# A change to a kernel

A Trainium2 kernel in raw Bass. Each change is traced through the code before it is run; then its result is given, and at the end why.

## The inputs

From the reference program:

~~~python
kernel_name = 'mk_gnn_preln_d2_gnn_r32_90ac50'
~~~

The reference program's inputs, by name, type and shape:

~~~text
x: float32 [3125, 128]
src: int32 [50000]
dst: int32 [50000]
L0_gnn_W1: float32 [256, 256]
L0_gnn_b1: float32 [256]
L0_gnn_W2: float32 [512, 128]
L0_gnn_b2: float32 [128]
L1_gnn_W_l0: float32 [256, 128]
L1_gnn_b_l0: float32 [256]
L1_gnn_W_r0: float32 [256, 128]
L1_gnn_W_l1: float32 [256, 256]
L1_gnn_b_l1: float32 [256]
L1_gnn_W_r1: float32 [256, 256]
L1_gnn_W_lin1: float32 [256, 256]
L1_gnn_b_lin1: float32 [256]
L1_gnn_W_lin2: float32 [128, 256]
L1_gnn_b_lin2: float32 [128]
~~~

## The kernel

This version passes the check below. Parts that the changes do not touch are left out, as marked.

~~~python
from contextlib import ExitStack
import concourse.bass as bass
from concourse import mybir
F32 = mybir.dt.float32
F16 = mybir.dt.float16
I32 = mybir.dt.int32
ALU = mybir.AluOpType
ACT = mybir.ActivationFunctionType
AX = mybir.AxisListType.X
ds = bass.ds
N = 3125
E = 50000
D = 128
H = 256
P = 125
S = N // P
ER = 125
EC = E // ER
WD = 5
NWIN = N // WD
KEY = 128
WKEY = WD * S * KEY
CAP = 128
GW = 4
QG = NWIN // P
DIV_M, DIV_S = 4195, 19
C = 500
NFULL = N // C
NCH = NFULL + 1
BANK = 512
NW = 14
HALVES = {True: ((0, 2), (2, 4)), False: ((0, 1),)}
LN_SCALE = 4096.0
# ... lines 34 to 39 stand in the diff
def width(full):
    return C if full else N - NFULL * C
def sage_program(nc, x, src, dst, W1, b1, W2, b2, Wl0, bl0, Wr0, Wl1, bl1, Wr1, Wa, ba, Wb, bb, out):
    ctx = ExitStack()
    with ctx:
        def sb(name, cols, dt=F32):
            return ctx.enter_context(nc.sbuf_tensor(name, [128, cols], dt))
        sems = {}
        def sem(name):
            if name not in sems:
                sems[name] = ctx.enter_context(nc.semaphore(name))
            return sems[name]
        def over(t, at, cols, dt):
            n = cols * (2 if dt == F16 else 4) // 2
            v = t[:, at // 2:at // 2 + n]
            return v if dt == F16 else v.bitcast(dt)
        key_d = nc.dram_tensor("key_d", [E + ER * 2], F32, kind="Internal").ap()
# ... lines 57 to 60 left out
        hs_d1 = nc.dram_tensor("hs_d1", [N, 2 * D], F16, kind="Internal").ap()
        hs_d2 = nc.dram_tensor("hs_d2", [N, 2 * D], F16, kind="Internal").ap()
        hs_d3 = nc.dram_tensor("hs_d3", [N, 2 * D], F16, kind="Internal").ap()
        hs_d4 = nc.dram_tensor("hs_d4", [N, 2 * H], F16, kind="Internal").ap()
        adj = sb("adj", S * N + 1, F16)
        hs_a = sb("hs_a", S * 2 * D, F16)
        hs_b = sb("hs_b", S * 2 * H, F16)
        wts = sb("wts", 1024)
        invc = sb("invc", C)
        aggT = sb("aggT", 2 * C)
        actT = sb("actT", 2 * C)
        zT = sb("zT", C)
        identf = sb("identf", 128)
        identh = sb("identh", 128, F16)
        st = sb("st", 24)
        iota = sb("iota", P * GW, F16)
        col = sb("col", 40)
        ps = ctx.enter_context(nc.psum_tensor("ps", [128, 8 * BANK], F32))
        def bank(i, cols=BANK, rows=128):
            return ps[0:rows, i * BANK:i * BANK + cols]
        b1c, b2c, bl0c, bl1c, bac, bbc = (col[:, 0:2], col[:, 2:3], col[:, 3:5], col[:, 5:7], col[:, 7:9], col[:, 9:10])
        s3, is3, b3s = col[:, 10:12], col[:, 12:14], col[:, 14:16]
# ... lines 83 to 89 stand in the diff
        bndz = col[:, 26:27]
        mhalf = col[:, 28:32]
        o = [0]
        def lay(cols, dt):
            at = o[0]
            o[0] += (cols * (2 if dt == F16 else 4) + 63) // 64 * 64
            return over(adj, at, cols, dt)
# ... lines 97 to 117 stand in the diff
        iota5 = lay(C, F16)[0:ER]
        zeros = lay(C, F16)[0:ER]
        onesh = lay(128, F16)[0:ER]
        oh = lay(C, F16)[0:ER]
# ... lines 122 to 127 stand in the diff
        by_window = lambda t: t.rearrange("p (v w) -> p v w", w=GW)
        ohp = [by_window(over(hs_b, up + 2560 + 1024 * i, P * GW, F16)) for i in range(4)]
        ohn = [by_window(over(hs_b, up + 6656 + 1024 * i, P * GW, F16)) for i in range(4)]
        iota4 = by_window(iota)
        selfT = over(hs_b, up + 10752, C, F32)
        xin, yc, sqb, x1b = (over(hs_b, up + 2048 * i, 4 * D, F32)[0:P] for i in range(4))
        selfc = over(hs_b, up + 8192, C, F32)
        bns = over(hs_b, up + 10240, 4 * 6, F32)[0:P]
        mv = over(hs_b, up + 10368, 4 * 2, F32)[0:P]
        w4 = over(hs_a, 0, 1792, F32)
        x1in = over(hs_a, 7168, 4 * D, F32)[0:P]
        outb = over(hs_a, 9216, 4 * D, F32)[0:P]
        w1v = wts[:, 0:512].rearrange("p (k o) -> p k o", k=2)
        w2v = wts[:, 512:1024].rearrange("p (k o) -> p k o", k=4)
        ha = hs_a[0:P]
# ... lines 143 to 150 stand in the diff
            return v[:, :, part, :]
        class Link:
            def __init__(self, eng, name, base=0):
                self.eng, self.sem, self.base, self.n = eng, sem(name), base, 0
            def __call__(self, ins):
                self.n += 1
                ins.then_inc(self.sem, 1)
                self.eng.wait_ge(self.sem, self.base + self.n)
        def wait_past(eng, name, value):
            if not isinstance(value, int) or value > 0:
                eng.wait_ge(sem(name), value)
        def chunks(eng, emit):
            emit(0, True)
# ... lines 164 to 195 stand in the diff
            lk(last)
            if in_loop:
                lk.eng.sem_inc(sem(p + "stats_seen"), 1)
            for t in range(T):
                last = nc.vector.bn_aggr(mean_var[:, 2 * t:2 * t + 2], stats[:, 6 * t:6 * t + 6])
            lk(last)
            mv2 = tiles(mean_var[:, 0:2 * T], 2)
            nc.vector.tensor_scalar(out_v, mv2[:, :, 1], 1e-5, LN_SCALE ** -2, ALU.add, ALU.mult).then_inc(sem(p + "var"), 1)
            nc.vector.tensor_tensor(tiles(XC[:, 0:T * D], D), tiles(X[:, 0:T * D], D),
                                    mv2[:, :, 0:1].to_broadcast([P, T, D]), ALU.subtract).then_inc(sem(p + "centred"), 1)
        block = ctx.enter_context(nc.Block())
        h0v = ha.rearrange("p (t k d) -> p t k d", k=2, d=D)
        WN = {"l0": (0, 1, 2), "r0": (256, 1, 2), "l1": (512, 2, 2), "r1": (1024, 2, 2), "a": (1536, 2, 2), "b": (2048, 2, 1)}
        def sp_layers(sp, slow):
            if not slow:
                sp.wait_ge(sem("inverse"), 1)
                with nc.allow_non_contiguous_dma(reason="runs of 5 inverse degrees"):
                    sp.dma_start(inv_d.rearrange("(g q j) -> q g j", q=P, j=WD),
                                 deg.rearrange("q (g j) -> q g j", j=WD)).then_inc(sem("inv_out"), 16)
            else:
                def store_inv(c, full):
                    sp.wait_ge(sem("sd_inv"), c + 1)
                    sp.dma_start(inv_d[ds(c * C, width(full))].rearrange("(o e) -> o e", o=1),
                                 invc[0:1, 0:width(full)]).then_inc(sem("inv_out"), 16)
                    sp.wait_ge(sem("inv_out"), 16 * c + 16)
                    sp.sem_inc(sem("inv_out_seen"), 1)
                chunks(sp, store_inv)
            ninv = NCH if slow else 1
            sp.wait_ge(sem("inv_out"), 16 * ninv)
# ... lines 225 to 237 left out
            sp.wait_ge(sem("n_low"), 1)
# ... lines 239 to 249 left out
            sp.dma_start(wts[:, 0:512], wt_d[:, 0:512]).then_inc(sem("w0_in"), 16)
# ... lines 251 to 255 left out
            def load_x(c, full):
                sp.dma_start(tiles(xin[:, 0:width(full) // P * D], D),
                             x[ds(c * C, width(full)), :].rearrange("(t p) d -> p t d", p=P)).then_inc(sem("p2_x"), 16)
# ... lines 259 to 261 left out
            def step2(c, full, nxt):
# ... lines 263 to 270 left out
                sp.dma_start(x1_d[ds(c * C, width(full)), :].rearrange("(t p) d -> p t d", p=P),
                             tiles(x1b[:, 0:width(full) // P * D], D)).then_inc(sem("p2_x1_out"), 16)
# ... lines 273 to 294 left out
            def step4(c, full, nxt):
# ... lines 296 to 299 left out
                sp.dma_start(out[ds(c * C, width(full)), :].rearrange("(t p) d -> p t d", p=P),
                             tiles(outb[:, 0:width(full) // P * D], D)).then_inc(sem("p4_out"), 16)
# ... lines 302 to 305 left out
        def branch(eng, layers):
            eng.wait_ge(sem("flag"), 1)
# ... lines 308 to 312 left out
        def pool_layers(pool, slow):
# ... lines 314 to 318 left out
            def gathers(ph, hd, w, c):
                with pool.Fori(0, EC) as j:
                    u = c * EC + j
                    pool.wait_ge(sem(f"p{ph}_edge"), 2 * u + 2)
                    pool.sem_inc(sem(f"p{ph}_edge_seen"), 1)
                    pool.indirect_dma_start(gbuf[:, 0:2 * w], None, hd,
                                            bass.IndirectOffsetOnAxis(idx, 0)).then_inc(sem(f"p{ph}_gathered"), 16)
# ... lines 326 to 336 left out
            def rstd2(c, full):
                nt = width(full) // P
                pool.wait_ge(sem("p2_var"), c + 1)
                nc.gpsimd.tensor_tensor(st[0:P, 16:16 + nt], st[0:P, 12:12 + nt], mhalf[0:P, 0:nt], ALU.pow).then_inc(sem("p2_rstd"), 1)
# ... lines 341 to 344 left out
        def dve_slow(dve, ph, c):
            with dve.Fori(0, EC) as j:
# ... lines 347 to 349 left out
                nc.vector.tensor_scalar(oh, iota5, dstrel[:, ds(j, 1)], None, ALU.is_equal).then_inc(sem(f"p{ph}_edge"), 1)
            dve.wait_ge(sem(f"p{ph}_edge"), 2 * EC * (c + 1))
            Link(dve, f"dve_slow{ph}", c)(nc.vector.tensor_scalar(dstrel, dstrel, float(-C), None, ALU.add))
        def pe_slow(pe, ph, c, full, accs, w):
# ... lines 354 to 356 left out
            with pe.Fori(0, EC) as j:
                u = c * EC + j
# ... lines 359 to 369 left out
        def dve_layers(dve, slow):
            if slow:
                dve.wait_ge(sem("slow_consts"), 3)
                dve.sem_inc(sem("p0_edge_used"), 1)
                Link(dve, "dve_s0")(nc.vector.tensor_copy(dstrel, dstf))
                def degrees(c, full):
                    n = width(full)
                    lk = Link(dve, "dve_s1", c)
                    dve_slow(dve, 0, c)
                    dve.wait_ge(sem("p0_agg"), c + 1)
                    wait_past(dve, "inv_out", 16 * c)
                    lk(nc.vector.tensor_scalar(invc[:, 0:n], bank(2, n), 1.0, None, ALU.max))
                    nc.vector.reciprocal(invc[:, 0:n], invc[:, 0:n]).then_inc(sem("sd_inv"), 1)
                chunks(dve, degrees)
            def slow_reset(ph):
                if slow:
                    dve.sem_inc(sem(f"p{ph}_edge_used"), 1)
                    Link(dve, f"dve_s{ph + 1}")(nc.vector.tensor_copy(dstrel, dstf))
            def group(g, slot, full, wait):
# ... lines 389 to 391 left out
                for oh, key in ((ohp[slot], kp), (ohn[slot], kn)):
                    last = nc.vector.tensor_tensor(oh[:, :, 0:nw], iota4[:, :, 0:nw],
                                                   key[:, ds(win, nw)].unsqueeze(1).to_broadcast([128, P, nw]), ALU.is_equal)
# ... lines 395 to 398 left out
                    group(c * S + i, i - 1, full, c * S + i - 3)
            def build_rest(c, full):
                group(c * S + 3, 2, full, c * S)
                with dve.Fori(0, (S - 4) // 3) as h:
# ... lines 403 to 408 stand in the diff
                dve.wait_ge(sem("p1_agg"), c + 1)
                wait_past(dve, "p1_h1", 2 * c)
                nc.vector.tensor_tensor(aggT[:, 0:n], bank(2, n), invc[:, 0:n], ALU.mult).then_inc(sem("p1_agg_out"), 1)
            def self_out(c, full):
# ... lines 413 to 415 left out
                nc.vector.tensor_scalar(selfT[:, 0:n], bank(7, n), b2c, None, ALU.add).then_inc(sem("p1_self"), 1)
            def low(c, full):
                nt = width(full) // P
                dve.wait_ge(sem("p1_high"), c + 1)
                nc.vector.tensor_tensor(hs_write(hbz, c, full, 1, D), tiles(bank(3, nt * D, P), D),
                                        hs_write(hbz, c, full, 0, D), ALU.subtract).then_inc(sem("p1_low"), 1)
            def slow1(c, full):
# ... lines 423 to 425 left out
                low(c, full)
            def step1(c, full, nxt, first=False, second=False):
                if nxt is not None:
                    build_first(c + 1, nxt)
                if not first:
                    agg_out(c - 1, True)
                    if not second:
                        low(c - 2, True)
# ... lines 434 to 436 left out
                    self_out(c - 1, True)
            slow_reset(1)
            if slow:
                chunks(dve, slow1)
# ... lines 441 to 446 stand in the diff
                    step1(c, True, True)
                step1(NFULL - 1, True, False)
                step1(NFULL, False, None)
                agg_out(NFULL, False)
                low(NFULL - 1, True)
                self_out(NFULL, False)
                low(NFULL, False)
            slow_reset(2)
            dve.wait_ge(sem("p1_self_out"), 16 * NCH)
            def step2(c, full):
                n = width(full)
                nt = n // P
                lk = Link(dve, "dve2", 3 * c)
                if slow:
                    dve_slow(dve, 2, c)
                o2 = aggT[:, 0:n]
# ... lines 463 to 465 left out
                nc.vector.scalar_tensor_tensor(o2, ps[:, ds(c * BANK, n)], izs, invc[:, 0:n], ALU.mult, ALU.mult).then_inc(sem("p2_agg_out"), 1)
                dve.wait_ge(sem("p2_agg_out"), c + 1)
                dve.wait_ge(sem("p2_self"), 16 * c + 16)
                nc.vector.tensor_tensor(o2, o2, selfc[:, 0:n], ALU.add).then_inc(sem("p2_sum"), 1)
                bc = lambda a: a.unsqueeze(2).to_broadcast([P, nt, D])
                v = lambda t: tiles(t[:, 0:nt * D], D)
                m, sm, ls = st[0:P, 0:nt], st[0:P, 4:4 + nt], st[0:P, 8:8 + nt]
                y = tiles(bank(7, nt * D, P), D)
                dve.wait_ge(sem("p2_turned"), c + 1)
                lk(nc.vector.tensor_reduce(m, y, AX, ALU.max))
                nc.vector.tensor_tensor(v(yc), y, bc(m), ALU.subtract).then_inc(sem("p2_shifted"), 1)
# ... lines 477 to 479 left out
                nc.vector.tensor_tensor(v(x1b), v(xin), v(yc), ALU.add).then_inc(sem("p2_x_used"), 1)
                dve.wait_ge(sem("p2_exp"), c + 1)
                nc.vector.tensor_reduce(sm, v(sqb), AX, ALU.add).then_inc(sem("p2_expsum"), 1)
                dve.wait_ge(sem("p2_lse"), c + 1)
                dve.wait_ge(sem("p2_x_used"), c + 1)
                nc.vector.tensor_tensor(v(x1b), v(x1b), bc(ls), ALU.subtract).then_inc(sem("p2_x1"), 1)
                dve.wait_ge(sem("p2_x1"), c + 1)
                dve.sem_inc(sem("p2_x1_seen"), 1)
                ln_stats(lk, x1b, yc, nt, bns, mv, st[0:P, 12:12 + nt], "p2_", in_loop=True)
                dve.wait_ge(sem("p2_high"), c + 1)
                nc.vector.tensor_tensor(hs_write(ha, c, full, 1, D), v(sqb), hs_write(ha, c, full, 0, D),
                                        ALU.subtract).then_inc(sem("p2_low"), 1)
# ... lines 492 to 494 left out
            def step3(c, full):
# ... lines 496 to 502 left out
                nc.vector.tensor_tensor(aggT[:, 0:n], bank(2, n), invc[:, 0:n], ALU.mult).then_inc(sem("p3_agg_out"), 1)
                for k, (t0, t1) in enumerate(HALVES[full]):
                    dve.wait_ge(sem("p3_high"), 2 * c + k + 1)
                    nc.vector.tensor_tensor(hs_write(hbz, c, full, 1, H)[:, t0:t1], tiles(bank(6 + k, (t1 - t0) * H, P), H),
                                            hs_write(hbz, c, full, 0, H)[:, t0:t1], ALU.subtract).then_inc(sem("p3_low"), 1)
            chunks(dve, step3)
            slow_reset(4)
            def step4(c, full):
# ... lines 511 to 516 left out
                for h in range(2):
                    dve.wait_ge(sem("p4_agg"), 2 * c + h + 1)
                    nc.vector.tensor_tensor(aggT[:, h * C:h * C + n], bank(h, n), invc[:, 0:n], ALU.mult).then_inc(sem("p4_agg_out"), 1)
# ... lines 520 to 522 left out
                nc.vector.tensor_tensor(outb[:, 0:nt * D], bank(3, nt * D, P), x1in[:, 0:nt * D], ALU.add).then_inc(sem("p4_sum"), 1)
            chunks(dve, step4)
        def act_layers(act, slow):
            def build(c, full, a, b):
                nd = C // S if full else WD
                def group(g, k):
                    act.wait_ge(sem("counted"), g + 1)
                    at = g * (C // S) if full else NFULL * C + (g - NFULL * S) * WD
                    v = adj[0:P, 0:S * N].rearrange("p (t n) -> p t n", n=N)
                    nc.scalar.activation(v[:, :, ds(at, nd)], bank(k, nd * S, P).rearrange("p (d t) -> p t d", t=S),
                                         ACT.Copy).then_inc(sem("evicted"), 1)
# ... lines 534 to 538 left out
            def h0_turned(c, full):
# ... lines 540 to 542 left out
                nc.scalar.activation(aggT[:, C:C + n], bank(6, n), ACT.Copy).then_inc(sem("p1_h0T"), 1)
            def relu(c, full):
                n = width(full)
                wait_past(act, "p1_selfs", c)
                for m in range(2):
                    act.wait_ge(sem("p1_h1"), 2 * c + m + 1)
                    nc.scalar.activation(actT[:, m * C:m * C + n], bank(4 + m, n), ACT.Relu, bias=b1c[:, m:m + 1]).then_inc(sem("p1_relu"), 1)
            def z_out(c, full):
# ... lines 551 to 553 left out
                nc.scalar.activation(zT[:, 0:n], bank(6, n), ACT.Identity, scale=zs).then_inc(sem("p1_zT"), 1)
            def high(c, full):
                nt = width(full) // P
                act.wait_ge(sem("p1_turned"), c + 1)
                nc.scalar.activation(hs_write(hbz, c, full, 0, D), tiles(bank(3, nt * D, P), D), ACT.Copy).then_inc(sem("p1_high"), 1)
            def whole(c, full):
                for part in (h0_turned, relu, z_out, high):
                    part(c, full)
            def step1(c, full, nxt, first=False, second=False):
                if not first:
                    h0_turned(c - 1, True)
                    if not second:
                        high(c - 2, True)
                for part, a, b in ((relu, 0, CUT1), (z_out, CUT1, CUT2), (None, CUT2, S - 1)):
                    if nxt is not None:
                        build(c + 1, nxt, a, b)
                    if part and not first:
                        part(c - 1, True)
# ... lines 572 to 583 stand in the diff
                step1(NFULL - 1, True, False)
                step1(NFULL, False, None)
                high(NFULL - 1, True)
                whole(NFULL, False)
            def step2(c, full):
# ... lines 589 to 596 left out
                for t in range(nt):
                    last = nc.scalar.activation(sqb[:, t * D:(t + 1) * D], yc[:, t * D:(t + 1) * D], ACT.Relu,
                                                scale=st[0:P, 16 + t:17 + t])
                last.then_inc(sem("p2_relu"), 1)
                act.wait_ge(sem("p2_relu"), c + 1)
                nc.scalar.activation(hs_write(ha, c, full, 0, D), tiles(v(sqb), D), ACT.Copy).then_inc(sem("p2_high"), 1)
            chunks(act, step2)
            act.wait_ge(sem("p2_x1_out"), 16 * NCH)
            def step3(c, full):
# ... lines 606 to 609 left out
                nc.scalar.activation(aggT[:, C:C + n], bank(3, n), ACT.Copy).then_inc(sem("p3_ownT"), 1)
                wait_past(act, "p3_turned", 2 * c)
                for m in range(2):
                    act.wait_ge(sem("p3_h3"), 2 * c + m + 1)
                    nc.scalar.activation(actT[:, m * C:m * C + n], bank(4 + m, n), ACT.Relu, bias=b3s[:, m:m + 1],
                                         scale=s3[:, m:m + 1]).then_inc(sem("p3_relu"), 1)
                for k, (t0, t1) in enumerate(HALVES[full]):
                    act.wait_ge(sem("p3_turned"), 2 * c + k + 1)
                    nc.scalar.activation(hs_write(hbz, c, full, 0, H)[:, t0:t1], tiles(bank(6 + k, (t1 - t0) * H, P), H),
                                         ACT.Copy).then_inc(sem("p3_high"), 1)
            chunks(act, step3)
            h3T = wts[:, 0:2 * C]
            def step4(c, full):
                n = width(full)
                for m in range(2):
# ... lines 625 to 627 left out
                    nc.scalar.activation(h3T[:, m * C:m * C + n], bank(2 + m, n), ACT.Copy).then_inc(sem("p4_ownT"), 1)
                for m in range(2):
                    act.wait_ge(sem("p4_h4"), 2 * c + m + 1)
                    nc.scalar.activation(actT[:, m * C:m * C + n], bank(4 + m, n), ACT.Relu, bias=bl1c[:, m:m + 1]).then_inc(sem("p4_relu"), 1)
                for m in range(2):
                    act.wait_ge(sem("p4_lin1"), 2 * c + m + 1)
                    nc.scalar.activation(aggT[:, m * C:m * C + n], bank(6 + m, n), ACT.Relu, bias=bac[:, m:m + 1]).then_inc(sem("p4_relu2"), 1)
                act.wait_ge(sem("p4_lin2"), c + 1)
                nc.scalar.activation(h3T[:, 0:n], bank(2, n), ACT.Identity, bias=bbc).then_inc(sem("p4_lin2T"), 1)
            chunks(act, step4)
        def pe_layers(pe, slow):
# ... lines 639 to 674 left out
            def hidden1(c, full):
# ... lines 676 to 679 left out
                for m in range(2):
                    dense(4 + m, n, [(w1v[:, 0, m * 128:m * 128 + 128], aggT[:, C:C + n]),
                                     (w1v[:, 1, m * 128:m * 128 + 128], aggT[:, 0:n])]).then_inc(sem("p1_h1"), 1)
            def second1(c, full):
                n = width(full)
                pe.wait_ge(sem("p1_relu"), 2 * c + 2)
                dense(6, n, [(w2v[:, 2 + m, :], actT[:, m * C:m * C + n]) for m in range(2)]).then_inc(sem("p1_zm"), 1)
                wait_past(pe, "p1_self", c)
                dense(7, n, [(w2v[:, m, :], actT[:, m * C:m * C + n]) for m in range(2)]).then_inc(sem("p1_selfs"), 1)
# ... lines 689 to 728 left out
            pe.wait_ge(sem("n_low"), 1)
            pe.wait_ge(sem("w1_scaled"), 1)
# ... lines 731 to 796 left out
            def hidden3(c, full):
# ... lines 798 to 801 left out
                for m in range(2):
                    dense(4 + m, n, [(wts[:, 256 + m * 128:384 + m * 128], aggT[:, C:C + n]),
                                     (wts[:, m * 128:m * 128 + 128], aggT[:, 0:n])]).then_inc(sem("p3_h3"), 1)
            def turn3(c, full):
                pe.wait_ge(sem("p3_relu"), 2 * c + 2)
                wait_past(pe, "p3_low", 2 * c)
                for k, (t0, t1) in enumerate(HALVES[full]):
                    for t in range(t0, t1):
                        for m in range(2):
                            at = ((t - t0) * 2 + m) * 128
                            last = nc.tensor.transpose(bank(6 + k, 4 * D, P)[:, at:at + 128],
                                                       actT[:, m * C + t * P:m * C + (t + 1) * P], identf[:])
# ... lines 814 to 820 left out
            h3T = wts[:, 0:2 * C]
            def own4(c, full):
                wait_past(pe, "p4_lin2T", c)
                own(hbz, H, 0, 2, c, full).then_inc(sem("p4_own"), 1)
                wait_past(pe, "p4_sum", c)
                own(hbz, H, 1, 3, c, full).then_inc(sem("p4_own"), 1)
            def hidden4(c, full):
# ... lines 828 to 832 left out
                for m in range(2):
                    o = slice(m * 128, m * 128 + 128)
                    dense(4 + m, n, [(r1v[:, 0, o], h3T[:, 0:n]), (r1v[:, 1, o], h3T[:, C:C + n]),
                                     (l1v[:, 0, o], aggT[:, 0:n]), (l1v[:, 1, o], aggT[:, C:C + n])]).then_inc(sem("p4_h4"), 1)
            def lin1(c, full):
# ... lines 838 to 840 left out
                for m in range(2):
                    o = slice(m * 128, m * 128 + 128)
                    dense(6 + m, n, [(av[:, k, o], actT[:, k * C:k * C + n]) for k in range(2)]).then_inc(sem("p4_lin1"), 1)
            def lin2(c, full):
                n = width(full)
                pe.wait_ge(sem("p4_relu2"), 2 * c + 2)
                dense(2, n, [(bv[:, k, :], aggT[:, k * C:k * C + n]) for k in range(2)]).then_inc(sem("p4_lin2"), 1)
            def turn4(c, full):
                pe.wait_ge(sem("p4_lin2T"), c + 1)
                for t in range(width(full) // P):
                    last = nc.tensor.transpose(bank(3, 4 * D, P)[:, t * D:(t + 1) * D], h3T[:, t * P:(t + 1) * P], identf[:])
                last.then_inc(sem("p4_turned"), 1)
            staged(4, [(fixed(0), hbz, H, 0), (fixed(1), hbz, H, 1)],
# ... lines 854 to 856 left out
                for part in (own4, hidden4, lin1, lin2, turn4):
                    part(NFULL, False)
        @block.sync
# ... lines 860 to 881 stand in the diff
        @block.gpsimd
        def _(pool):
            nc.gpsimd.memset(identf[:], 0.0).then_inc(sem("pool"), 1)
            nc.gpsimd.memset(identh[:], 0.0).then_inc(sem("pool"), 1)
# ... lines 886 to 892 stand in the diff
                nc.gpsimd.affine_select(out=t[:], in_=t[:], compare_op=ALU.not_equal, fill=1.0, base=0,
                                        pattern=[[-1, 128]], channel_multiplier=1).then_inc(sem("ident"), 1)
            nc.gpsimd.iota(thr, [[WD * P, QG]], base=0, channel_multiplier=WD,
                           allow_small_or_imprecise_dtypes=True).then_inc(sem("iota"), 1)
            nc.gpsimd.iota(iota4, [[1, P], [0, GW]], base=0, channel_multiplier=0,
                           allow_small_or_imprecise_dtypes=True).then_inc(sem("iota"), 1)
            pool.wait_ge(sem("rowi"), 1)
            pool.wait_ge(sem("key_out"), 32)
# ... lines 901 to 912 stand in the diff
            lk = Link(dve, "dve")
            dve.wait_ge(sem("dst_in"), 16)
            nc.vector.tensor_copy(dstf, dst_i).then_inc(sem("dstf"), 1)
            dve.wait_ge(sem("src_in"), 16)
            lk(nc.vector.tensor_scalar(t_i, src_i, float(DIV_M), None, ALU.mult))
            lk(nc.vector.tensor_scalar(s_i, t_i, DIV_S, None, ALU.logical_shift_right))
            dve.wait_ge(sem("dstf"), 1)
            lk(nc.vector.scalar_tensor_tensor(keyf, dstf, float(S * KEY), src_i, ALU.mult, ALU.add))
            nc.vector.scalar_tensor_tensor(keyf, s_i, float(KEY - P), keyf, ALU.mult, ALU.add).then_inc(sem("keys"), 1)
            dve.wait_ge(sem("ident"), 2)
            nc.vector.tensor_scalar(diag, identf[0:ER, 0:ER], dstf[:, 0:1], None, ALU.mult).then_inc(sem("diag"), 1)
# ... lines 924 to 976 stand in the diff
                lk(nc.vector.tensor_scalar(bound, bound, TOP, None, ALU.mult))
# ... lines 978 to 1026 stand in the diff
                at, kt, mt = WN[name]
                for k in range(kt):
# ... lines 1029 to 1050 stand in the diff
def kernel(**inputs):
    import numpy as _np
    import concourse.bacc as _bacc
    from concourse import mybir as _mybir
# ... lines 1055 to 1065 left out
~~~

## The check

Each version is built for the chip and then run in the instruction-level simulator with its race detector on. The run must end, and the outputs must be finite and agree with the reference within bounds. A version can fail by a data race, a semaphore race, a deadlock, NaN or inf, wrong values, a read of memory that it has not written, or a refusal by the build. The simulator fills memory that was never written with NaN and refuses most reads of bytes that still belong to an earlier tile.

## Change 1, to the kernel above

~~~diff
--- before.py
+++ after.py
@@ -34,6 +34,7 @@
 LN_BOUND = 11.5
 TOP = 32768.0
 SLOT0 = 3
+XA = 10
 CUT1, CUT2 = 6, 12
 EXP_MASK = 0x7F800000
 EXP_FLIP = 254 << 23
@@ -83,7 +84,8 @@
         zs, izs = col[:, 16:17], col[:, 17:18]
         bnd = col[:, 18:20]
         tmp2 = col[:, 20:22]
-        epsc = col[:, 22:23]
+        bl0a = col[:, 32:34]
+        b1a = col[:, 34:36]
         ones_c = col[:, 23:24]
         flag_f = col[:, 24:25]
         flag_i = col[:, 25:26].bitcast(I32)
@@ -97,21 +99,21 @@
         dst_i, src_i, t_i, s_i = (lay(EC, I32)[0:ER] for _ in range(4))
         dstf, keyf, dstrel = (lay(EC, F32)[0:ER] for _ in range(3))
         rows = lay(QG * EC, F32)[0:P]
-        gk = lay(QG * CAP, F32)[0:P]
-        scr = lay(2 * H * QG, F32)
-        xs0, xc0, sq0 = (lay(S * D, F32)[0:P] for _ in range(3))
+        junk = [lay(128, F32)[0:P] for _ in range(3 * QG)]
+        absw = lay(768, F32)
         wn = lay(2304, F32)
         wt_s = lay(2304, F32)
         thr = lay(QG, F32)[0:P]
         wbase = lay(QG, F32)[0:P]
-        cnt = lay(8 * QG, F32)[0:P]
+        below = lay(QG, F32)[0:P]
         rowi = lay(QG, I32)[0:P]
         rowf = lay(QG, F32)[0:P]
         starti = lay(QG, I32)[0:P]
         diag = lay(ER, F32)[0:ER]
         onesf = lay(128, F32)
-        deg = lay(QG * WD, F32)[0:P]
-        st0 = lay(S * 4, F32)[0:P]
+        bns0 = lay(S * 6, F32)[0:P]
+        mv0 = lay(S * 2, F32)[0:P]
+        var0, nmean0, rstd0, nmr0, mhalf0 = (lay(S, F32)[0:P] for _ in range(5))
         k_i = lay(NWIN, I32)
         kp_i = lay(NWIN, I32)
         padk = lay(256, F32)
@@ -122,6 +124,13 @@
         gbuf = lay(2 * H, F16)[0:ER]
         idx = lay(1, I32)[0:ER]
         assert o[0] <= S * N * 2
+        gk = aggT[0:P, 0:QG * CAP]
+        cnt = aggT[0:P, QG * CAP:QG * CAP + QG * (WD + 1)].rearrange("p (g j) -> p g j", j=WD + 1)
+        deg = aggT[0:P, QG * (CAP + WD + 1):QG * (CAP + WD + 1) + QG * WD]
+        junk4 = [t.bitcast(F16)[0:P, i * CAP:(i + 1) * CAP] for t, n in ((actT[:, :], 2 * 2 * C // CAP), (zT[:, :], 2 * C // CAP))
+                 for i in range(n)]
+        assert len(junk4) >= QG * (WD - 1)
+        xs0 = over(hs_b, 0, S * D, F32)[0:P]
         up = S * 2 * D * 2
         kp = over(hs_b, up, NWIN, F16)
         kn = over(hs_b, up + 1280, NWIN, F16)
@@ -143,8 +152,6 @@
         hbz = hs_b[0:P]
         def tiles(t, w):
             return t.rearrange("p (t d) -> p t d", d=w)
-        def absolute(o, v):
-            return nc.vector.tensor_scalar(o.bitcast(I32), v.bitcast(I32), 0x7FFFFFFF, None, ALU.bitwise_and)
         def hs_write(h, c, full, part, w):
             n = width(full) // P
             v = h[:, ds(c * (4 * 2 * w), n * 2 * w)].rearrange("p (t k d) -> p t k d", k=2, d=w)
@@ -164,32 +171,6 @@
             with eng.Fori(1, NFULL) as c:
                 emit(c, True)
             emit(NFULL, False)
-        def ln_dve(dve, lk, p, k, X, XC, SQ, stat, T, hi, lo, before=None):
-            m, v = stat[:, 0:T], stat[:, T:2 * T]
-            bc = lambda a: a.unsqueeze(2).to_broadcast([P, T, D])
-            X3, XC3, SQ3 = (tiles(t, D) for t in (X, XC, SQ))
-            lk(nc.vector.tensor_reduce(m, X3, AX, ALU.add))
-            lk(nc.vector.tensor_scalar(m, m, 1.0 / D, None, ALU.mult))
-            nc.vector.tensor_tensor(XC3, X3, bc(m), ALU.subtract).then_inc(sem(p + "centred"), 1)
-            if before:
-                before()
-            dve.wait_ge(sem(p + "squares"), k)
-            nc.vector.tensor_reduce(v, SQ3, AX, ALU.add).then_inc(sem(p + "sumsq"), 1)
-            dve.wait_ge(sem(p + "std"), k)
-            lk(nc.vector.reciprocal(v, v))
-            lk(nc.vector.tensor_scalar(v, v, LN_SCALE, None, ALU.mult))
-            dve.wait_ge(sem(p + "centred"), k)
-            nc.vector.tensor_tensor(SQ3, XC3, bc(v), ALU.mult).then_inc(sem(p + "normed"), 1)
-            dve.wait_ge(sem(p + "high"), k)
-            nc.vector.scalar_tensor_tensor(lo, SQ3, 0.0, hi, ALU.max, ALU.subtract).then_inc(sem(p + "low"), 1)
-        def ln_act(act, p, k, XC, SQ, stat, T, hi):
-            v = stat[:, T:2 * T]
-            act.wait_ge(sem(p + "centred"), k)
-            nc.scalar.activation(SQ, XC, ACT.Square).then_inc(sem(p + "squares"), 1)
-            act.wait_ge(sem(p + "sumsq"), k)
-            nc.scalar.activation(v, v, ACT.Sqrt, bias=epsc[0:P], scale=1.0 / D).then_inc(sem(p + "std"), 1)
-            act.wait_ge(sem(p + "normed"), k)
-            nc.scalar.activation(hi, tiles(SQ, D), ACT.Relu).then_inc(sem(p + "high"), 1)
         def ln_stats(lk, X, XC, T, stats, mean_var, out_v, p, in_loop=False):
             for t in range(T):
                 last = nc.vector.bn_stats(stats[:, 6 * t:6 * t + 6], X[:, t * D:(t + 1) * D])
@@ -403,6 +384,17 @@
                     for k in range(3):
                         g = c * S + 3 * h + 4 + k
                         group(g, k, full, g - 2)
+            def degrees_of_windows():
+                lk = Link(dve, "dve_deg")
+                for j in range(1, WD):
+                    for g in range(QG):
+                        last = nc.vector.tensor_scalar(junk4[(j - 1) * QG + g], gk[:, g * CAP:(g + 1) * CAP], float(j * S * KEY), None,
+                                                       ALU.is_lt, ALU.add, accum_out=cnt[:, g, j:j + 1])
+                lk(last)
+                lk(nc.vector.tensor_tensor(deg.rearrange("p (g j) -> p g j", j=WD), cnt[:, :, 1:WD + 1], cnt[:, :, 0:WD],
+                                           ALU.subtract))
+                lk(nc.vector.tensor_scalar(deg, deg, 1.0, None, ALU.max))
+                nc.vector.reciprocal(deg, deg).then_inc(sem("inverse"), 1)
             def agg_out(c, full):
                 n = width(full)
                 dve.wait_ge(sem("p1_inv"), 16 * c + 16)
@@ -441,6 +433,7 @@
             else:
                 build_first(0, True)
                 build_rest(0, True)
+                degrees_of_windows()
                 step1(0, True, True, first=True)
                 step1(1, True, True, second=True)
                 with dve.Fori(2, NFULL - 1) as c:
@@ -572,12 +565,11 @@
             if slow:
                 chunks(act, whole)
             else:
-                act.wait_ge(sem("n_low"), 1)
                 act.wait_ge(sem("wt_out"), 16)
-                act.wait_ge(sem("inv_out"), 16)
                 act.wait_ge(sem("onehot"), 1)
                 build(0, True, 0, S - 1)
                 step1(0, True, True, first=True)
+                act.wait_ge(sem("inv_out"), 16)
                 step1(1, True, True, second=True)
                 with act.Fori(2, NFULL - 1) as c:
                     step1(c, True, True)
@@ -860,22 +852,24 @@
         def _(sp):
             sp.dma_start(dst_i, dst.rearrange("(r e) -> r e", r=ER)).then_inc(sem("dst_in"), 16)
             sp.dma_start(src_i, src.rearrange("(r e) -> r e", r=ER)).then_inc(sem("src_in"), 16)
-            sp.dma_start(tiles(xs0, D), x.rearrange("(t p) d -> p t d", p=P)).then_inc(sem("x_in"), 16)
-            n = 0
+            sp.wait_ge(sem("padk"), 1)
+            sp.dma_start(key_d[E:E + 250].rearrange("(o e) -> o e", o=1), padk[0:1, 0:250]).then_inc(sem("key_out"), 16)
+            def load_x(t0, t1, name):
+                sp.dma_start(tiles(xs0[:, t0 * D:t1 * D], D),
+                             x[t0 * P:t1 * P, :].rearrange("(t p) d -> p t d", p=P)).then_inc(sem(name), 16)
+            load_x(0, XA, "x_in_a")
+            sp.wait_ge(sem("keys"), 1)
+            sp.dma_start(key_d[0:E].rearrange("(r e) -> r e", r=ER), keyf).then_inc(sem("key_out"), 16)
+            load_x(XA, S, "x_in_b")
             for name, w in (("l0", Wl0), ("r0", Wr0), ("l1", Wl1), ("r1", Wr1), ("a", Wa), ("b", Wb)):
                 at, kt, mt = WN[name]
                 sp.dma_start(wn[:, at:at + kt * mt * 128].rearrange("p (m k) -> p m k", m=mt),
                              w.rearrange("(m p) k -> p m k", p=128)).then_inc(sem("w_in"), 16)
-                n += 1
             sp.dma_start(w1v, W1.rearrange("(k p) o -> p k o", p=128)).then_inc(sem("w_in"), 16)
             sp.dma_start(w2v, W2.rearrange("(k p) o -> p k o", p=128)).then_inc(sem("w_in"), 16)
             for dstc, b, k in ((b1c, b1, 2), (bl0c, bl0, 2), (bl1c, bl1, 2), (bac, ba, 2), (b2c, b2, 1), (bbc, bb, 1)):
                 with nc.allow_non_contiguous_dma(reason="one bias per partition"):
                     sp.dma_start(dstc, b.rearrange("(k p) -> p k", k=k)).then_inc(sem("w_in"), 16)
-            sp.wait_ge(sem("keys"), 1)
-            sp.dma_start(key_d[0:E].rearrange("(r e) -> r e", r=ER), keyf).then_inc(sem("key_out"), 16)
-            sp.wait_ge(sem("padk"), 1)
-            sp.dma_start(key_d[E:E + 250].rearrange("(o e) -> o e", o=1), padk[0:1, 0:250]).then_inc(sem("key_out"), 16)
             sp.wait_ge(sem("wt"), 5)
             sp.dma_start(wt_d, wt_s).then_inc(sem("wt_out"), 16)
             branch(sp, sp_layers)
@@ -886,7 +880,7 @@
             nc.gpsimd.memset(padk[:, :], 1.2e7).then_inc(sem("padk"), 1)
             nc.gpsimd.memset(onesf[:, :], 1.0).then_inc(sem("ones"), 1)
             nc.gpsimd.memset(ones_c, 1.0).then_inc(sem("ones"), 1)
-            nc.gpsimd.memset(epsc, 1e-5).then_inc(sem("ones"), 1)
+            nc.gpsimd.memset(mhalf0, -0.5).then_inc(sem("mhalf0"), 1)
             nc.gpsimd.memset(mhalf, -0.5).then_inc(sem("mhalf"), 1)
             pool.wait_ge(sem("pool"), 2)
             for t in (identf, identh):
@@ -901,12 +895,21 @@
             for g in range(QG):
                 pool.indirect_dma_start(rows[:, g * EC:(g + 1) * EC], None,
                                         key_d[0:E].rearrange("(r e) -> r e", e=EC),
-                                        bass.IndirectOffsetOnAxis(rowi[:, g:g + 1], 0)).then_inc(sem(f"rows{g}"), 16)
+                                        bass.IndirectOffsetOnAxis(rowi[:, g:g + 1], 0)).then_inc(sem(f"gathered{g}"), 16)
             pool.wait_ge(sem("starti"), 1)
             for g in range(QG):
                 pool.indirect_dma_start(gk[:, g * CAP:(g + 1) * CAP], None,
                                         key_d.rearrange("(e o) -> e o", o=1),
-                                        bass.IndirectOffsetOnAxis(starti[:, g:g + 1], 0)).then_inc(sem(f"gk{g}"), 16)
+                                        bass.IndirectOffsetOnAxis(starti[:, g:g + 1], 0)).then_inc(sem(f"gathered{g}"), 16)
+            pool.wait_ge(sem("mhalf0"), 1)
+            pool.wait_ge(sem("n_var"), 2)
+            nc.gpsimd.tensor_tensor(rstd0, var0, mhalf0, ALU.pow).then_inc(sem("n_rstd"), 1)
+            pool.wait_ge(sem("n_rstd"), 1)
+            nc.gpsimd.tensor_tensor(nmr0, nmean0, rstd0, ALU.mult).then_inc(sem("n_rstd"), 1)
+            pool.wait_ge(sem("n_relu"), 1)
+            nc.gpsimd.tensor_copy(h0v[:, :, 0, :], tiles(xs0, D)).then_inc(sem("n_high"), 1)
+            pool.wait_ge(sem("n_high"), 1)
+            nc.gpsimd.tensor_tensor(h0v[:, :, 1, :], tiles(xs0, D), h0v[:, :, 0, :], ALU.subtract).then_inc(sem("n_low"), 1)
             branch(pool, pool_layers)
         @block.vector
         def _(dve):
@@ -924,53 +927,31 @@
             dve.wait_ge(sem("iota"), 2)
             dve.wait_ge(sem("firsts"), 1)
             for g in range(QG):
-                last = nc.vector.tensor_scalar(scr[0:P, 0:ER], bank(0, ER, P), thr[:, g:g + 1], None, ALU.is_lt, ALU.add,
+                last = nc.vector.tensor_scalar(junk[g][:, 0:ER], bank(0, ER, P), thr[:, g:g + 1], None, ALU.is_lt, ALU.add,
                                                accum_out=rowf[:, g:g + 1])
-                lk(last)
+            lk(last)
             lk(nc.vector.tensor_scalar(rowf, rowf, -1.0, 0.0, ALU.add, ALU.max))
             nc.vector.tensor_copy(rowi, rowf).then_inc(sem("rowi"), 1)
-            lk(nc.vector.tensor_scalar(wbase, thr, float(S * KEY), None, ALU.mult))
-            dve.wait_ge(sem("x_in"), 16)
-            def starts():
-                for g in range(QG):
-                    dve.wait_ge(sem(f"rows{g}"), 16)
-                    lk(nc.vector.tensor_scalar(scr[0:P, 0:EC], rows[:, g * EC:(g + 1) * EC], wbase[:, g:g + 1], None,
-                                               ALU.is_lt, ALU.add, accum_out=cnt[:, g:g + 1]))
-                lk(nc.vector.scalar_tensor_tensor(rowf, rowf, float(EC), cnt[:, 0:QG], ALU.mult, ALU.add))
-                nc.vector.tensor_copy(starti, rowf).then_inc(sem("starti"), 1)
-            ln_dve(dve, lk, "n_", 1, xs0, xc0, sq0, st0, S, h0v[:, :, 0, :], h0v[:, :, 1, :], before=starts)
+            nc.vector.tensor_scalar(wbase, thr, float(S * KEY), None, ALU.mult).then_inc(sem("wbase"), 1)
+            for t in range(S):
+                if t in (0, XA):
+                    dve.wait_ge(sem("x_in_b" if t else "x_in_a"), 16)
+                last = nc.vector.bn_stats(bns0[:, 6 * t:6 * t + 6], xs0[:, t * D:(t + 1) * D])
+            last.then_inc(sem("n_stats"), 1)
+            dve.wait_ge(sem("wbase"), 1)
             for g in range(QG):
-                dve.wait_ge(sem(f"gk{g}"), 16)
-                v = gk[:, g * CAP:(g + 1) * CAP]
-                nc.vector.tensor_scalar(v, v, wbase[:, g:g + 1], None, ALU.subtract).then_inc(sem("relative"), 1)
-            dve.wait_ge(sem("relative"), QG)
-            c3 = cnt[:, 0:(WD + 1) * QG].rearrange("p (g j) -> p g j", j=WD + 1)
-            for g in range(QG):
-                for j in range(WD + 1):
-                    last = nc.vector.tensor_scalar(scr[0:P, 0:CAP], gk[:, g * CAP:(g + 1) * CAP], float(j * S * KEY), None,
-                                                   ALU.is_lt, ALU.add, accum_out=c3[:, g, j:j + 1])
-                    lk(last)
-            d3 = deg.rearrange("p (g j) -> p g j", j=WD)
-            lk(nc.vector.tensor_tensor(d3, c3[:, :, 1:WD + 1], c3[:, :, 0:WD], ALU.subtract))
-            nc.vector.tensor_reduce(flag_f[0:P], deg, AX, ALU.add).then_inc(sem("held"), 1)
-            lk(nc.vector.tensor_scalar(deg, deg, 1.0, None, ALU.max))
-            nc.vector.reciprocal(deg, deg).then_inc(sem("inverse"), 1)
-            dve.wait_ge(sem("held_sum"), 1)
-            nc.vector.tensor_scalar(flag_i[0:1], bank(1, 1, 1), float(E), None, ALU.is_equal).then_inc(sem("flag"), 1)
-            dve.wait_ge(sem("keysT"), 1)
-            lk(nc.vector.tensor_copy(k_i[:, 0:4 * P], bank(2, 4 * P)))
-            lk(nc.vector.tensor_copy(k_i[:, 4 * P:NWIN], bank(3, P)))
-            lk(nc.vector.tensor_scalar(kp_i, k_i, KEY - 1, None, ALU.bitwise_and))
-            lk(nc.vector.tensor_copy(kp[:, :], kp_i))
-            lk(nc.vector.tensor_scalar(k_i, k_i, 7, None, ALU.arith_shift_right))
-            lk(nc.vector.tensor_scalar(kn[:, :], k_i, 200.0, -1.0, ALU.min, ALU.max))
-            dve.wait_ge(sem("w_in"), 16 * NW)
-            wa = scr[:, 0:512]
-            lk(nc.vector.tensor_reduce(bnd, wn[:, 0:256].rearrange("p (m k) -> p m k", m=2), AX, ALU.add, apply_absolute_value=True))
-            lk(nc.vector.tensor_reduce(tmp2, wn[:, 256:512].rearrange("p (m k) -> p m k", m=2), AX, ALU.add, apply_absolute_value=True))
+                dve.wait_ge(sem(f"gathered{g}"), 16)
+                last = nc.vector.tensor_scalar(rows[:, g * EC:(g + 1) * EC], rows[:, g * EC:(g + 1) * EC], wbase[:, g:g + 1], None,
+                                               ALU.is_lt, ALU.add, accum_out=below[:, g:g + 1])
+            lk(last)
+            lk(nc.vector.scalar_tensor_tensor(rowf, rowf, float(EC), below, ALU.mult, ALU.add))
+            nc.vector.tensor_copy(starti, rowf).then_inc(sem("starti"), 1)
+            dve.wait_ge(sem("absw"), 1)
+            nc.vector.tensor_reduce(bnd, wn[:, 0:256].rearrange("p (m k) -> p m k", m=2), AX, ALU.add, apply_absolute_value=True)
+            lk(nc.vector.tensor_reduce(tmp2, wn[:, 256:512].rearrange("p (m k) -> p m k", m=2), AX, ALU.add,
+                                       apply_absolute_value=True))
             lk(nc.vector.tensor_tensor(bnd, bnd, tmp2, ALU.add))
-            lk(absolute(tmp2, bl0c))
-            lk(nc.vector.scalar_tensor_tensor(bnd, bnd, LN_BOUND, tmp2, ALU.mult, ALU.add))
+            lk(nc.vector.scalar_tensor_tensor(bnd, bnd, LN_BOUND, bl0a, ALU.mult, ALU.add))
             def pow2(scale, inverse, bound):
                 lk(nc.vector.tensor_scalar(bound, bound, 1e-20, None, ALU.max))
                 lk(nc.vector.reciprocal(bound, bound))
@@ -978,49 +959,76 @@
                 lk(nc.vector.tensor_scalar(scale.bitcast(I32), bound.bitcast(I32), EXP_MASK, None, ALU.bitwise_and))
                 lk(nc.vector.tensor_scalar(inverse.bitcast(I32), scale.bitcast(I32), -1.0, float(EXP_FLIP), ALU.mult, ALU.add))
             pow2(s3, is3, bnd)
-            lk(nc.vector.tensor_tensor(b3s, bl0c, s3, ALU.mult))
-            dve.sem_inc(sem("scale3"), 1)
-            lk(absolute(wa, wts[:, 0:512]))
-            absolute(scr[:, 512:768], wts[:, 768:1024]).then_inc(sem("absw"), 1)
-            lk(absolute(tmp2, b1c))
+            nc.vector.tensor_tensor(b3s, bl0c, s3, ALU.mult).then_inc(sem("scale3"), 1)
             dve.wait_ge(sem("bound1"), 1)
-            nc.vector.scalar_tensor_tensor(bnd, bank(0, 2), LN_BOUND, tmp2, ALU.mult, ALU.add).then_inc(sem("bound1s"), 1)
+            nc.vector.scalar_tensor_tensor(bnd, bank(0, 2), LN_BOUND, b1a, ALU.mult, ALU.add).then_inc(sem("bound1s"), 1)
+            dve.wait_ge(sem("n_stats"), 1)
+            for t in range(S):
+                last = nc.vector.bn_aggr(mv0[:, 2 * t:2 * t + 2], bns0[:, 6 * t:6 * t + 6])
+            lk(last)
+            mv2 = tiles(mv0, 2)
+            nc.vector.tensor_scalar(var0, mv2[:, :, 1], 1e-5, LN_SCALE ** -2, ALU.add, ALU.mult).then_inc(sem("n_var"), 1)
+            nc.vector.tensor_scalar(nmean0, mv2[:, :, 0], -1.0, None, ALU.mult).then_inc(sem("n_var"), 1)
             dve.wait_ge(sem("boundz"), 1)
             lk(nc.vector.tensor_copy(bndz, bank(0, 3)[:, 2:3]))
             pow2(zs, izs, bndz)
-            nc.vector.tensor_scalar(wts[:, 0:512], wts[:, 0:512], 1.0 / LN_SCALE, None, ALU.mult).then_inc(sem("w1_scaled"), 1)
+            for g in range(QG):
+                dve.wait_ge(sem(f"gathered{g}"), 32)
+                v = gk[:, g * CAP:(g + 1) * CAP]
+                nc.vector.tensor_scalar(v, v, wbase[:, g:g + 1], None, ALU.subtract).then_inc(sem("relative"), 1)
+            for g in range(QG):
+                dve.wait_ge(sem("relative"), g + 1)
+                for j in (0, WD):
+                    last = nc.vector.tensor_scalar(junk[(1 + j // WD) * QG + g], gk[:, g * CAP:(g + 1) * CAP],
+                                                   float(j * S * KEY), None, ALU.is_lt, ALU.add, accum_out=cnt[:, g, j:j + 1])
+            lk(last)
+            lk(nc.vector.tensor_tensor(below, cnt[:, :, WD], cnt[:, :, 0], ALU.subtract))
+            nc.vector.tensor_reduce(flag_f[0:P], below, AX, ALU.add).then_inc(sem("held"), 1)
+            dve.wait_ge(sem("keysT"), 1)
+            nc.vector.tensor_copy(k_i[:, 0:4 * P], bank(2, 4 * P))
+            lk(nc.vector.tensor_copy(k_i[:, 4 * P:NWIN], bank(3, P)))
+            dve.wait_ge(sem("held_sum"), 1)
+            nc.vector.tensor_scalar(flag_i[0:1], bank(1, 1, 1), float(E), None, ALU.is_equal).then_inc(sem("flag"), 1)
+            lk(nc.vector.tensor_scalar(kp_i, k_i, KEY - 1, None, ALU.bitwise_and))
+            nc.vector.tensor_copy(kp[:, :], kp_i).then_inc(sem("split"), 1)
+            lk(nc.vector.tensor_scalar(k_i, k_i, 7, None, ALU.arith_shift_right))
+            nc.vector.tensor_scalar(kn[:, :], k_i, 200.0, -1.0, ALU.min, ALU.max).then_inc(sem("split"), 1)
+            dve.wait_ge(sem("split"), 2)
             branch(dve, dve_layers)
         @block.scalar
         def _(act):
-            act.wait_ge(sem("ones"), 3)
-            ln_act(act, "n_", 1, xc0, sq0, st0, S, h0v[:, :, 0, :])
-            act.wait_ge(sem("scale3"), 1)
+            act.wait_ge(sem("w_in"), 16 * NW)
+            nc.scalar.activation(absw[:, 0:512], wts[:, 0:512], ACT.Abs)
+            nc.scalar.activation(absw[:, 512:768], wts[:, 768:1024], ACT.Abs)
+            nc.scalar.activation(b1a, b1c, ACT.Abs)
+            nc.scalar.activation(bl0a, bl0c, ACT.Abs).then_inc(sem("absw"), 1)
+            nc.scalar.activation(wts[:, 0:512], wts[:, 0:512], ACT.Copy, scale=1.0 / LN_SCALE).then_inc(sem("w1_scaled"), 1)
             for k in range(5):
                 act.wait_ge(sem("wturned"), k + 1)
+                turned = ps[:, (4 + k % 4) * BANK:(5 + k % 4) * BANK]
                 if k == 0:
-                    nc.scalar.activation(wt_s[:, 0:512], bank(4), ACT.Copy, scale=1.0 / LN_SCALE).then_inc(sem("wt"), 1)
+                    nc.scalar.activation(wt_s[:, 0:512], turned, ACT.Copy, scale=1.0 / LN_SCALE).then_inc(sem("wt"), 1)
+                    act.wait_ge(sem("scale3"), 1)
                 elif k < 3:
                     for kt in range(2):
                         last = nc.scalar.activation(wt_s[:, 512 * k + 256 * kt:512 * k + 256 * kt + 256],
-                                                    bank(4 + k % 2)[:, 256 * kt:256 * kt + 256], ACT.Identity, scale=is3[:, kt:kt + 1])
+                                                    turned[:, 256 * kt:256 * kt + 256], ACT.Identity, scale=is3[:, kt:kt + 1])
                     last.then_inc(sem("wt"), 1)
                 else:
                     n = 512 if k == 3 else 256
-                    nc.scalar.activation(wt_s[:, 512 * k:512 * k + n], bank(4 + k % 2, n), ACT.Copy).then_inc(sem("wt"), 1)
+                    nc.scalar.activation(wt_s[:, 512 * k:512 * k + n], turned[:, 0:n], ACT.Copy).then_inc(sem("wt"), 1)
+            act.wait_ge(sem("n_rstd"), 2)
+            for t in range(S):
+                v = xs0[:, t * D:(t + 1) * D]
+                last = nc.scalar.activation(v, v, ACT.Relu, bias=nmr0[:, t:t + 1], scale=rstd0[:, t:t + 1])
+            last.then_inc(sem("n_relu"), 1)
             branch(act, act_layers)
         @block.tensor
         def _(pe):
-            pe.wait_ge(sem("ones"), 3)
+            pe.wait_ge(sem("ones"), 2)
             pe.wait_ge(sem("ident"), 2)
             pe.wait_ge(sem("diag"), 1)
             nc.tensor.matmul(bank(0, ER, P), onesf[0:ER, 0:P], diag, start=True, stop=True).then_inc(sem("firsts"), 1)
-            pe.wait_ge(sem("relative"), QG)
-            for g in range(QG):
-                at = 2 * BANK + g * P if g < 4 else 3 * BANK
-                last = nc.tensor.transpose(ps[:, at:at + P], gk[:, g * CAP:(g + 1) * CAP], identf[0:P, 0:P])
-            last.then_inc(sem("keysT"), 1)
-            pe.wait_ge(sem("held"), 1)
-            nc.tensor.matmul(bank(1, 1, 1), flag_f[0:P], onesf[0:P, 0:1], start=True, stop=True).then_inc(sem("held_sum"), 1)
             pe.wait_ge(sem("w_in"), 16 * NW)
             blocks = []
             for name in ("l0", "r0", "l1", "r1", "a", "b"):
@@ -1029,22 +1037,30 @@
                     for m in range(mt):
                         blocks.append(wn[:, at + (m * kt + k) * 128:at + (m * kt + k) * 128 + 128])
             for n, b in enumerate(blocks):
-                if n % 4 == 0 and n >= 8:
-                    pe.wait_ge(sem("wt"), n // 4 - 1)
-                last = nc.tensor.transpose(bank(4 + (n // 4) % 2)[:, (n % 4) * 128:(n % 4) * 128 + 128], b, identf[:])
+                if n == 16:
+                    pe.wait_ge(sem("wt"), 1)
+                last = nc.tensor.transpose(bank(4 + (n // 4) % 4)[:, (n % 4) * 128:(n % 4) * 128 + 128], b, identf[:])
                 if n % 4 == 3 or n == len(blocks) - 1:
                     last.then_inc(sem("wturned"), 1)
             pe.wait_ge(sem("absw"), 1)
+            pe.wait_ge(sem("rowi"), 1)
             for m in range(2):
                 for k in range(2):
-                    last = nc.tensor.matmul(bank(0)[:, m:m + 1], scr[:, k * 256 + m * 128:k * 256 + m * 128 + 128], ones_c,
+                    last = nc.tensor.matmul(bank(0)[:, m:m + 1], absw[:, k * 256 + m * 128:k * 256 + m * 128 + 128], ones_c,
                                             start=(k == 0), stop=(k == 1))
             last.then_inc(sem("bound1"), 1)
             pe.wait_ge(sem("bound1s"), 1)
             for m in range(2):
-                last = nc.tensor.matmul(bank(0)[:, 2:3], scr[:, 512 + m * 128:640 + m * 128], bnd[:, m:m + 1],
+                last = nc.tensor.matmul(bank(0)[:, 2:3], absw[:, 512 + m * 128:640 + m * 128], bnd[:, m:m + 1],
                                         start=(m == 0), stop=(m == 1))
             last.then_inc(sem("boundz"), 1)
+            for g in range(QG):
+                pe.wait_ge(sem("relative"), g + 1)
+                at = 2 * BANK + g * P if g < 4 else 3 * BANK
+                last = nc.tensor.transpose(ps[:, at:at + P], gk[:, g * CAP:(g + 1) * CAP], identf[0:P, 0:P])
+            last.then_inc(sem("keysT"), 1)
+            pe.wait_ge(sem("held"), 1)
+            nc.tensor.matmul(bank(1, 1, 1), flag_f[0:P], onesf[0:P, 0:1], start=True, stop=True).then_inc(sem("held_sum"), 1)
             branch(pe, pe_layers)
 _INS = ["x", "src", "dst", "L0_gnn_W1", "L0_gnn_b1", "L0_gnn_W2", "L0_gnn_b2", "L1_gnn_W_l0", "L1_gnn_b_l0", "L1_gnn_W_r0",
         "L1_gnn_W_l1", "L1_gnn_b_l1", "L1_gnn_W_r1", "L1_gnn_W_lin1", "L1_gnn_b_lin1", "L1_gnn_W_lin2", "L1_gnn_b_lin2"]
~~~

### Trace

1. Hunks in order.
 - Constants: `XA = 10`. `epsc` goes; `bl0a`, `b1a` take col 32:36.
 - Layout: `scr`, `xc0`, `sq0`, `st0` go from `adj`; 15 `junk` tiles, `absw`, `below`, `bns0`, `mv0` and five small tiles arrive.
 - `gk`, `cnt`, `deg` move to `aggT`, `junk4` to `actT`/`zT`, `xs0` to `hs_b`.
 - `ln_dve`, `ln_act`, `absolute` go; `degrees_of_windows` is added after `build_rest(0, True)`.
 - ACT branch: the `n_low` wait goes and the `inv_out` wait moves after `step1(0)`.
 - SP: loads are reordered, x is split into `x_in_a`/`x_in_b`.
 - Pool: `gathered{g}` replaces `rows{g}`/`gk{g}`; pow, product, f16 copy and subtract are added.
 - DVE, ACT, PE preludes are reordered; wn transposes rotate over banks 4 to 7.

2. Space and shapes. In `aggT`, `gk` is 0:640, `cnt` 640:670, `deg` 670:695, inside 1000. `junk4` offers 2000//128 = 15 plus 1000//128 = 7, so 22 against 20. `xs0` is 25*128*4 = 12800 bytes, and `up` = 25*2*128*2 = 12800, so it ends where `kp` begins. col has 40 columns; `mhalf` ends at 32. The large `adj` items sum to roughly 48 KB of 156250 bytes.

3. Does ACT's fast path overwrite `gk`, `cnt` or `deg` early? `h0_turned(0)` writes `aggT[:, C:C + n]`, columns 500:1000, over all three. It first runs in `step1(1, ...)`, because `step1(0, True, True, first=True)` skips it. Before it stands `act.wait_ge(sem("inv_out"), 16)`. That needs the SP store of `deg`, which waits `inverse`, posted by the last instruction of `degrees_of_windows`. The same wait orders `relu(0)` on `actT` and `z_out(0)` on `zT` after the `junk4` writes. DVE's `agg_out(0)` writes columns 0:500 after its own links. The overlap is real and this wait closes it.

4. Does that wait make a cycle? ACT in `step1(0)` builds chunk 1, whose onehots DVE makes in `step1(0)`, after `degrees_of_windows`. `inverse` is posted before that, and what SP's store needs of ACT, such as `wt` = 5 and the evictions of `build(0)`, stands ahead of ACT's `inv_out` wait. There is no cycle.

5. Is anything in `adj` live when ACT's `build` writes, now without `n_low`? Pool reads `var0`, `mhalf0`, `nmean0`, `rstd0`; ACT waited `n_rstd` 2 before the relus. `rstd0`/`nmr0` are otherwise read only by ACT's own earlier relus, which post `n_relu`; Pool waits it before posting `n_low`, PE waits `n_low` before its counts, and ACT's `build` waits `counted`. `rows`, `wbase`, `below` and `junk` finish before `flag`. `absw` is read by PE before `boundz`, which DVE waits before `flag`. `k_i`/`kp_i` are read after `flag`, but `act.wait_ge(sem("onehot"), 1)` comes from DVE after `dve.wait_ge(sem("split"), 2)`. `wt_s` is held by `wt_out`, and `wn` by PE's transposes ahead of `wturned`. None is live.

6. Is `xs0` in `hs_b` safe? Pool's last read posts `n_low`. The next writers of those bytes are `high` and `low`, behind `p1_turned`, and `pe.wait_ge(sem("n_low"), 1)` is printed ahead of PE's use of h0.

7. Semaphore `gathered{g}`: rows raises it to 16. The second gather is issued after `starti`, which DVE posts only after waiting 16 on all five. Later waits ask 32, so no wait can be met by the wrong DMA. `key_out` has two DMAs and is waited only at 32. `n_var` is two increments waited at 2; `ones` has two memsets left and PE asks 2.

8. DVE read-after-write, for which the Trainium skill's VectorE page wants a semaphore. `rowf` counts end with `lk(last)`; `wbase` has its own semaphore; `below` and `cnt` have `lk(last)`; `bnd` is followed by the linked `tmp2`; `bns0` is waited by `n_stats`; `mv0` by `lk(last)`. `junk` write-after-write: indices 0..4, then (1+0)*5+g = 5..9 and (1+1)*5+g = 10..14, all distinct. `junk4` index (j-1)*5+g runs 0..19. `cnt` j = 1..4 is filled in the branch, j = 0 and 5 in the prelude, so the difference reads six written columns.

9. Prelude deadlock? SP: `padk`, x part a, `keys`, then the rest; `keys` needs only dst and src. ACT waits `w_in`, gives `absw`, evicts k=0, then waits `scale3`. DVE reaches `scale3` after rows, `starti` and `absw`. PE needs `wt` 1 at n=16 and then `absw`, `rowi`. DVE waits `bound1`, posts `n_var`, then waits `boundz`. Pool issues the gk gathers before `n_var`. ACT then waits `n_rstd`. Every wait points to an earlier producer.

10. PSUM. Blocks n = 0..19 give k = 0..4 in banks 4,5,6,7,4; bank 4 is rewritten only after `wt` 1, so k=0 is read. Bank 0: the `bound1` matmul waits `rowi`, posted after the linked reads; column 2 waits `bound1s`. Banks 2 and 3 are copied by DVE, with the link before `flag`. What stops fast-path groups from writing banks 4 to 7 while ACT still evicts k=1..4? Lines 639 to 674 are left out; nothing printed shows a collision.

11. Values. `var0` is (var+1e-5)/4096², so pow -0.5 gives 4096/std; bias is -mean*rstd; the relu equals the former LN_SCALE product. High plus residual follows on Pool, all operands in SBUF. `w1_scaled` now comes from ACT, after the same engine's Abs reads of `wts`. The held edge count is cnt[5] minus cnt[0], the former telescoped sum of deg. `pow2` gets the same bounds with Abs from ACT.

12. Operand legality. Pool pow and multiply read 125x25 fp32 in SBUF, the form `rstd2` uses. The fp16 `junk4` outputs carry fp32 `accum_out`, so counts up to 128 are exact. Abs is among the functions the skill lists as filler in every table set. bn_stats over 128 elements is the form in `ln_stats`.

13. Weighing: no certain fault was found. The riskiest new access is `deg` and `cnt` in `aggT` under `h0_turned(0)`, closed by `act.wait_ge(sem("inv_out"), 16)` before `step1(1)`. The residual risk is an unordered access behind the unseen PE lines, a race. The forecast is a pass.

Verdict before the run: it passes the check (chance of passing: 77 in 100).

### Result

The version passed the check.

## Why change 1 passed

A near version failed with a semaphore race:

~~~text
SemaphoreRace: DVE (I-836) waits for semaphore $104 x_in >= 16, which can be met by SP (I-56) (incremented it to 16) and also by SP (I-59) (incremented it to 32): on hardware the wait may pass after either.
~~~

From that version to this one (the hunks that bear on the fault; 3 others are left out):

~~~diff
--- before.py
+++ after.py
@@ -852,11 +855,11 @@
             sp.wait_ge(sem("padk"), 1)
             sp.dma_start(key_d[E:E + 250].rearrange("(o e) -> o e", o=1), padk[0:1, 0:250]).then_inc(sem("key_out"), 16)
-            def load_x(t0, t1):
+            def load_x(t0, t1, name):
                 sp.dma_start(tiles(xs0[:, t0 * D:t1 * D], D),
-                             x[t0 * P:t1 * P, :].rearrange("(t p) d -> p t d", p=P)).then_inc(sem("x_in"), 16)
-            load_x(0, XA)
+                             x[t0 * P:t1 * P, :].rearrange("(t p) d -> p t d", p=P)).then_inc(sem(name), 16)
+            load_x(0, XA, "x_in_a")
             sp.wait_ge(sem("keys"), 1)
             sp.dma_start(key_d[0:E].rearrange("(r e) -> r e", r=ER), keyf).then_inc(sem("key_out"), 16)
-            load_x(XA, S)
+            load_x(XA, S, "x_in_b")
             for name, w in (("l0", Wl0), ("r0", Wr0), ("l1", Wl1), ("r1", Wr1), ("a", Wa), ("b", Wb)):
                 at, kt, mt = WN[name]
@@ -933,5 +936,5 @@
             for t in range(S):
                 if t in (0, XA):
-                    dve.wait_ge(sem("x_in"), 16 if t == 0 else 32)
+                    dve.wait_ge(sem("x_in_b" if t else "x_in_a"), 16)
                 last = nc.vector.bn_stats(bns0[:, 6 * t:6 * t + 6], xs0[:, t * D:(t + 1) * D])
             last.then_inc(sem("n_stats"), 1)
~~~

The easiest place to break is the split load of `x`. `load_x` runs twice on SP: tiles 0 to 9, then 10 to 24. DVE starts `bn_stats` on the first ten tiles before the second load is needed. In this version the first load raises `x_in_a` and the second `x_in_b`, and `dve.wait_ge(sem("x_in_b" if t else "x_in_a"), 16)` asks 16 of each, so only one DMA can meet each wait.

The near version raised one `x_in` from both. Its message says that DVE's wait for 16 can be met by SP I-56 or by SP I-59. These are likely the two `load_x` DMAs, since the differing lines are those calls and that wait.

The deciding rule is in the message and on the Trainium skill's DMA page: two DMAs in flight on one semaphore can fill the count between them. Each load spans 125 partitions. If the partition dim goes out slowest, k is 5 and the sequencer posts 11 at once per load, so two loads give 22 before any data lands (not run).

The other overlap, `h0_turned(0)` over `gk`, `cnt` and `deg` in `aggT`, is held by `act.wait_ge(sem("inv_out"), 16)` before `step1(1)`.

The trace in hindsight. The forecast was right. Steps 3 to 5 decided it: they closed the `aggT`, `actT`, `zT` and most of the `adj` reuse with printed waits. The reasons are incomplete: step 1 lists the split into `x_in_a`/`x_in_b`, but no later step tests it, and step 7 counts `gathered{g}`, `key_out`, `n_var` and `ones` without it.

Step 10 is false in "Blocks n = 0..19". `WN` gives 2+2+4+4+4+2 = 18 blocks, so n runs 0..17, and k = 4 holds two blocks.

Step 10 rested on left-out PE lines. The pass shows that the simulator's race detector found no race on banks 4 to 7; the check names no bank collision, and it settles nothing about a chip. Steps 4 and 6 also lean on left-out parts of `branch`, `group` and the PE layers.

To carry over. When one DMA load is split in two so that work can start on the first part, check that each part's DMA raises a semaphore of its own, or that the second part's increment is ordered after the wait for the first part or after the first part's increment.
